# A change to a kernel

A Trainium2 kernel in raw Bass. Each change is traced through the code before it is run; then its result is given, and at the end why.

## The inputs

From the reference program:

~~~python
kernel_name = 'mk_gnn_resnorm_d4_gnn_r8_887f20'
~~~

The reference program's inputs, by name, type and shape:

~~~text
x: float32 [1250, 1024]
src: int32 [21250]
dst: int32 [21250]
L0_gnn_qmask: float32 [50, 60, 2]
L0_gnn_W1: float32 [1024, 512]
L0_gnn_b1: float32 [512]
L0_gnn_gate_w: float32 [4, 1024, 1]
L0_gnn_gate_b: float32 [4, 1]
L1_gnn_W_self0: float32 [1024, 1024]
L1_gnn_W_neigh0: float32 [1024, 1024]
L1_gnn_b0: float32 [1024]
L1_gnn_W_self1: float32 [1024, 1024]
L1_gnn_W_neigh1: float32 [1024, 1024]
L1_gnn_b1: float32 [1024]
L2_gnn_W: float32 [1024, 1024]
L2_gnn_a: float32 [1, 2048]
L3_gnn_W: float32 [1024, 1024]
L3_gnn_b: float32 [1024]
~~~

## The kernel

This version passes the check below. Parts that the changes do not touch are left out, as marked.

~~~python
import numpy as np
import concourse.bass as bass
from concourse import mybir
from contextlib import ExitStack
from dataclasses import dataclass
from itertools import accumulate
N, D, E = 1250, 1024, 21250
T = 125
NT = N // T
# ... lines 10 to 28 stand in the diff
X0_AT = [2 * k for k in range(8)]
X_FROM = 16
X_UNITS = 64
X_AT = [X_FROM + u * (NC - X_FROM) // X_UNITS for u in range(X_UNITS)]
X_END = [X_AT[8 * n + 7] for n in range(8)]
@dataclass
# ... lines 35 to 41 left out
class Waiter:
    def __init__(self, eng):
        self.eng, self.seen = eng, {}
    def wait_ge(self, sem, v):
        if v > self.seen.get(id(sem), 0):
            self.eng.wait_ge(sem, v)
            self.seen[id(sem)] = v
# ... lines 49 to 71 left out
def numbered(*kinds):
    at = [j for j, job in enumerate(JOBS) if job.kind in kinds]
    return at, {j: i for i, j in enumerate(at)}
# ... lines 75 to 80 left out
for _j, _job in enumerate(JOBS):
    if _job.w >= 0:
        LAST_X[_job.w] = _j
FIRST_X = {h: next(j for j, job in enumerate(JOBS) if job.w == h) for h in LAST_X}
# ... lines 85 to 97 left out
FI = {j: i for i, j in enumerate(FJ)}
PJ = [j for j, job in enumerate(JOBS) if job.kind in ("gate", "att", "kept", "loop") or job.second]
PI = {j: i for i, j in enumerate(PJ)}
J0 = {k: next(j for j, job in enumerate(JOBS) if job.kind == "gate" and job.layer == k) for k in range(4)}
# ... lines 102 to 174 left out
def banks():
    idle, had, held, bank, before = list(range(6)), [None] * 6, {}, {}, {}
    for j, job in enumerate(JOBS):
        if job.kind == "x1":
            b = 4 + j % 2
            bank[j], before[j], had[b] = b, had[b], j
            continue
        b = idle.pop(0)
        bank[j], before[j] = b, had[b]
        had[b] = j
        if job.kind in ("mean", "self"):
# ... lines 186 to 188 left out
            else:
                idle += [bank[other], b] if JOBS[other].kind == "mean" else [b, bank[other]]
                had[bank[other]] = had[b] = j
        else:
            idle.append(b)
    return bank, before
# ... lines 195 to 197 left out
for _j, _job in enumerate(JOBS):
    if _job.second:
        PARTNER[_j] = next(i for i, o in enumerate(JOBS) if o.kind in ("mean", "self") and o.kind != _job.kind
                           and (o.d, o.half, o.layer) == (_job.d, _job.half, _job.layer))
W2_AT = {}
for _j, _job in enumerate(JOBS):
    if _job.layer == 1 and _job.half == 0 and (_job.kind == "self" or (_job.kind == "z" and _job.d > 3)):
        W2_AT[_j] = len(W2_AT)
def r_uses():
    of, by, n = {}, {}, 0
    for j, job in enumerate(JOBS):
# ... lines 209 to 220 left out
def tail_groups():
    of, all_ = {}, [6 + i % 2 for i in range(3 * NT + 1)]
    amid = {}
    for j, job in enumerate(JOBS):
# ... lines 225 to 253 left out
    TAIL_AT.setdefault(tail_turn(_j), []).append(_j)
AMID_AT = {tail_turn(j) + 1: j for j in AMID}
TAIL_FIRST = {j for j in FJ if finishes(j) == 1 or finishes(j) == 0 and j + 3 < LAST_GATE}
def same_bank_before(i):
    return next((k for k in range(i - 1, -1, -1) if GROUP_BANK[k] == GROUP_BANK[i]), None)
# ... lines 259 to 265 stand in the diff
    AXX = mybir.AxisListType.X
    FMAX = 3.0e38
    def dram(name, shape, dt):
        return nc.dram_tensor(name, shape, dt, kind="Internal").ap()
    a_d = dram("a_d", (NT, 128, NT * T), i16)
    at_d = dram("at_d", (NT, 128, NT * T), i16)
    x_d = [dram(f"x_d{i}", (NT, 128, D), f32) for i in range(3)]
    xT_d = [xT] + [dram(f"xT_d{i}", (NT, 128, 8 * T), f32) for i in range(1, 4)]
# ... lines 274 to 277 left out
    WHALF = [W1]
    for wn, wsf in ((Wn0, Ws0), (Wn1, Ws1)):
        for f in range(2):
            WHALF += [wn[:, f * HW:(f + 1) * HW], wsf[:, f * HW:(f + 1) * HW]]
    for w in (W2, W3):
# ... lines 283 to 285 left out
    with ctx:
        def sb(name, shape, dt, c=None):
            return (c or ctx).enter_context(nc.sbuf_tensor(name, shape, dt))
        def sem(name):
            return ctx.enter_context(nc.semaphore(name))
        te, ve, ac, po, sy = nc.tensor, nc.vector, nc.scalar, nc.gpsimd, nc.sync
# ... lines 292 to 299 left out
        ones = sb("ones", [128, 4], f32)
        half = sb("half", [128, 2 * NT], f32)
# ... lines 302 to 306 left out
        sm = sb("sm", [128, 16], f32)
# ... lines 308 to 316 left out
        bank = [ctx.enter_context(nc.psum_tensor(f"bank{i}", [128, HW], f32)) for i in range(8)]
# ... lines 318 to 321 left out
        GW = sb("GW", [128, 2, D], f32)
# ... lines 323 to 326 left out
        Ml = [sb("Ml0", [T, NT, T], fr)]
        TF = [sb(f"Tt{i}", [128, NT * T], f32) for i in range(2)]
        Tt = [t[0:T, :].rearrange("p (a c) -> p a c", c=T) for t in TF]
        ArF = [sb(f"Ar{i}", [128, NT, T], i16) for i in range(2)]
        Ar = [t[0:T, :, :] for t in ArF]
# ... lines 332 to 341 stand in the diff
        oL = [sb(f"oL{i}", [T, BATCH, T + 1], bf, ca) for i in range(2)]
        zz = sb("zz", [128, HW], bf, ca)
        Af = [sb(f"Af{i}", [T, NT, T], f32, ca) for i in range(2)]
        AF16 = [sb(f"A16{i}", [128, NT, T], i16, ca) for i in range(2)]
        AT16 = [sb(f"AT16{i}", [128, NT, T], i16, ca) for i in range(2)]
        A16 = [t[0:T, :, :] for t in AF16]
        ca.close()
# ... lines 349 to 361 left out
        STG = [ws[0][:], ws[1][:]] + [TF[i // 2][:, (i % 2) * HW:(i % 2) * HW + HW] for i in range(4)] + [u[:] for u in UF] + \
            [GW[:, 1, f * HW:(f + 1) * HW] for f in range(2)] + [XB[:, f * HW:(f + 1) * HW] for f in range(2)]
        d_edge, d_gb, d_b = sem("d_edge"), sem("d_gb"), sem("d_b")
        d_stage = [sem(f"d_stage{i}") for i in range(12)]
        d_xs = [sem(f"d_xs{i}") for i in range(2)]
        d_ar = [sem(f"d_ar{i}") for i in range(2)]
        d_t = [sem(f"d_t{i}") for i in range(2)]
        d_m = [sem(f"d_m{i}") for i in range(3)]
        d_r = [sem(f"d_r{i}") for i in range(4)]
        d_gw = [sem(f"d_gw{i}") for i in range(2)]
        d_yl = [sem(f"d_yl{i}") for i in range(2)]
        d_ul = [sem(f"d_ul{i}") for i in range(2)]
        d_a = [sem(f"d_a{i}") for i in range(2)]
        d_at = [sem(f"d_at{i}") for i in range(2)]
        d_xt = [sem(f"d_xt{i}") for i in range(2)]
        d_xo = [sem(f"d_xo{i}") for i in range(2)]
        d_ol = [sem(f"d_ol{i}") for i in range(2)]
        d_or = [sem(f"d_or{i}") for i in range(2)]
        s_pad, s_p, s_zz = sem("s_pad"), sem("s_p"), sem("s_zz")
        s_pool0, s_flag, s_a16, s_ok, s_ol, s_ch, s_ev = (sem(n) for n in (
            "s_pool0", "s_flag", "s_a16", "s_ok", "s_ol", "s_ch", "s_ev"))
        s_deg, s_rstd = sem("s_deg"), sem("s_rstd")
        s_xh, s_xl, s_wh, s_wl = (sem(n) for n in ("s_xh", "s_xl", "s_wh", "s_wl"))
        s_tanh, s_sum, s_leak, s_exp, s_mul = (sem(n) for n in ("s_tanh", "s_sum", "s_leak", "s_exp", "s_mul"))
        s_mh, s_ml, s_half, s_diag = (sem(n) for n in ("s_mh", "s_ml", "s_half", "s_diag"))
        s_mm, s_ms, s_tt, s_te = (sem(n) for n in ("s_mm", "s_ms", "s_tt", "s_te"))
        s_zh, s_zl, s_g, s_post, s_pq = (sem(n) for n in ("s_zh", "s_zl", "s_g", "s_post", "s_pq"))
# ... lines 389 to 394 stand in the diff
        gS, gP = sem("gS"), sem("gP")
        own = {"v": 0, "a": 0, "p": 0}
        def chain(e, ins):
            own[e] += 1
            ins.then_inc(s_own[e], 1)
        def t_release(q, j):
# ... lines 401 to 403 left out
            if JOBS[j].kind == "att":
                q.wait_ge(s_half, JOBS[j].d + 1)
# ... lines 406 to 426 left out
        def build_over(q):
            q.wait_ge(s_ch, NC)
# ... lines 429 to 489 left out
        def sync_program(_):
            q = Waiter(sy)
            def stage(g):
                h, k = divmod(g, 8)
                stage_free(q, g)
                sy.dma_start(STG[staging(g)], WHALF[h][k * 128:(k + 1) * 128, :]).then_inc(d_stage[staging(g)], 16)
# ... lines 496 to 510 left out
            def load_r(i, src):
                r_release(q, i - 4)
                sy.dma_start(RF[i % 4][:], src).then_inc(d_r[i % 4], 16)
            def load(j):
                job = JOBS[j]
                if job.kind in ("x1", "z", "self"):
# ... lines 517 to 527 left out
                    sy.dma_start(xs[i % 2][:], src.rearrange("p (k n) -> p k n", k=8)).then_inc(d_xs[i % 2], 16)
                    return
                if job.kind == "mean" and job.d == 0:
                    f, l = job.half, job.layer - 1
                    prev = next((o for o in range(j - 1, -1, -1) if JOBS[o].second), None)
                    load_bias((b0, bb1)[l][f * HW:(f + 1) * HW], prev)
                if job.kind == "loop" and job.d == 0:
                    prev = next(o for o in range(j - 1, -1, -1) if o in PI)
                    load_bias(b3[job.half * HW:(job.half + 1) * HW], prev)
                if job.kind == "gate" and job.d == 5 and job.layer < 2:
                    load_gate(job.layer + 2)
                if job.kind == "kept":
                    t_release(q, T_BEFORE[j])
                    m_stored(q, ATT[job.d])
                    sy.dma_start(TF[t_slot(j)][:], m_d[job.d]).then_inc(d_t[t_slot(j)], 16)
# ... lines 543 to 558 left out
                sy.dma_start(ArF[i % 2][:], src).then_inc(d_ar[i % 2], 16)
            def store_left(d):
                q.wait_ge(s_pu, d + 1)
                q.wait_ge(d_ul[d % 2], 16 * (d // 2))
                sy.dma_start(ul_d[d], UF[d % 2][:]).then_inc(d_ul[d % 2], 16)
            def late(j):
                job = JOBS[j]
                if j == LAST_GATE + 2:
                    q.wait_ge(s_post, PI[J0[3]])
                    for i in range(2):
                        sy.dma_start(GW[:, i, :], a2[0:1, i * D:(i + 1) * D].partition_broadcast(128)
                                     .rearrange("p o c -> p (o c)")).then_inc(d_gw[i], 16)
                if j in W2_AT:
# ... lines 572 to 574 left out
                    sy.dma_start(RF[i % 4][:], W2[k * 128:(k + 1) * 128, h * HW:(h + 1) * HW]).then_inc(d_r[i % 4], 16)
                    return
                if j + 2 < NJ and JOBS[j + 2].kind == "att":
                    o = j + 2
                    q.wait_ge(s_mul, mul_done(o))
                    sy.dma_start(m_d[JOBS[o].d], T3[t_slot(o)]).then_inc(d_m[JOBS[o].d % 3], 16)
# ... lines 581 to 598 left out
            def result(j):
# ... lines 600 to 604 left out
                sy.dma_start(o[0:120, :], r[0:120, :]).then_inc(d_or[0], 16)
                sy.dma_start(o[120:T, :], r[120:T, :]).then_inc(d_or[1], 16)
            def store_x1(d):
                q.wait_ge(s_g, d + 1)
                q.wait_ge(d_yl[d % 2], 16 * (d // 2))
                sy.dma_start(yl_d[d], GF[:, d, :]).then_inc(d_yl[d % 2], 16)
            def store_counts(b):
                q.wait_ge(s_a16, b + 1)
                q.wait_ge(d_a[b % 2], 16 * (b // 2))
                sy.dma_start(a_d[b].rearrange("p (a c) -> p a c", c=T), AF16[b % 2][:]).then_inc(d_a[b % 2], 16)
                q.wait_ge(s_te, at_group(b, 2) + 1)
# ... lines 616 to 622 stand in the diff
            load(1)
            sy.dma_start(GB[:], gb.rearrange("k o -> o k").partition_broadcast(128).rearrange("p o k -> p (o k)")) \
                .then_inc(d_gb, 16)
            load_bias(b1, None)
            load_gate(0)
            load_gate(1)
# ... lines 629 to 654 left out
        def tensor_program(_):
            q = Waiter(te)
            big = {}
            def x_part(j, k, upper=True):
                job, i = JOBS[j], XI[j]
                o = bank[BANK[j]][0:T, :]
# ... lines 661 to 668 left out
                if upper:
                    te.matmul(o, xh[i % 2][:, k, :], wh[s][:], start=(k == 0), stop=False)
                te.matmul(o, xh[i % 2][:, k, :], wl[s][:], start=False, stop=False)
                m = te.matmul(o, xl[i % 2][:, k, :], wh[s][:], start=False, stop=(k == 7))
                if k == 7:
                    m.then_inc(s_mm, 1)
            def x0_upper(k):
                q.wait_ge(s_xh, 1)
                q.wait_ge(s_wh, k + 1)
                te.matmul(bank[BANK[0]][0:T, :], xh[0][:, k, :], wh[k][:], start=(k == 0), stop=False)
# ... lines 679 to 683 left out
            def attention_row(j):
# ... lines 685 to 691 left out
                te.transpose(bank[b][0:T, 0:T], PQ[0][1][:, d:d + 1].to_broadcast([T, T]), ident[0:T, 0:T]) \
                    .then_inc(s_tt, 1)
            def at_part(b, n):
# ... lines 695 to 699 left out
                for k in range(u, w):
                    m = te.transpose(bank[6 + i % 2][0:T, (k - u) * T:(k - u + 1) * T], Af[b % 2][:, k, :],
# ... lines 702 to 730 left out
            def build():
                q.wait_ge(s_pool0, 3)
                q.wait_ge(s_zz, 1)
                q.wait_ge(s_flag, 1)
                te.matmul(bank[7][0:1, 0:1], sm[0:T, 1:2], ones[0:T, 0:1], start=True, stop=True).then_inc(s_row, 1)
                q.wait_ge(s_flag, 2)
# ... lines 737 to 757 left out
                with nc.body("pe_general", valid_engines=[te.engine]):
                    te.sem_inc(gP, 1)
                    for t in range(NT):
                        for b in range(3 * t, 3 * t + 3):
                            zeroed(b, False)
                            w = NT * (BLOCK[b][1] - BLOCK[b][0])
                            with te.Fori(0, NC) as c:
                                te.wait_ge(gS, 2)
                                te.sem_clear(gS)
                                te.matmul(bank[b % 4][0:T, 0:w], oL[0][:, 0, 0:T], oK[0][:, 0:w], start=False,
# ... lines 768 to 776 left out
                    te.br("pe_counted")
# ... lines 778 to 785 left out
            def m_product(j):
                job, i = JOBS[j], MI[j] % 3
                o = bank[BANK[j]][0:T, :]
# ... lines 789 to 792 left out
                for n, s in enumerate(order):
# ... lines 794 to 798 left out
                    te.matmul(o, Mh[i][:, s, :], zh, start=(n == 0), stop=False)
                    if full:
                        te.matmul(o, Mh[i][:, s, :], zl, start=False, stop=False)
                        q.wait_ge(s_ml, part)
                        m = te.matmul(o, Ml[i][:, s, :], zh, start=False, stop=(n == NT - 1))
                    else:
                        if s == NT - 1:
                            q.wait_ge(s_ml, part)
                            with te.If(big["v"] > 0):
                                for r in range(NT):
                                    te.matmul(o, Ml[i][:, r, :], z_tile(z + r)[0], start=False, stop=False)
                        m = te.matmul(o, Mh[i][:, s, :], zl, start=False, stop=(s == NT - 1))
# ... lines 811 to 815 left out
            def last_product():
# ... lines 817 to 824 left out
                for n, (u, w) in enumerate(PARTS):
                    o = bank[LAST_BANKS[n]][0:T, u:w]
                    for s in range(NT):
                        zh, zl = z_tile(z + s)
                        te.matmul(o, Mh[i][:, s, :], zh[:, u:w], start=(s == 0), stop=False)
                        if s == NT - 1:
                            with te.If(big["v"] > 0):
                                for r in range(NT):
                                    te.matmul(o, Ml[i][:, r, :], z_tile(z + r)[0][:, u:w], start=False, stop=False)
                        m = te.matmul(o, Mh[i][:, s, :], zl[:, u:w], start=False, stop=(s == NT - 1))
                    m.then_inc(s_part, 1)
            def row_sums(j):
                d = JOBS[j].d
                q.wait_ge(s_half, d + 1)
# ... lines 839 to 848 stand in the diff
                n = 0
                for i, what, b in GROUPS[j]:
                    prev = same_bank_before(i)
                    if prev is not None:
                        q.wait_ge(s_te, prev + 1)
# ... lines 854 to 859 left out
                    if what == "row":
                        q.wait_ge(s_post, PI[j] + 1)
                        col = PQ[(job.layer + 1) % 2][0]
                        te.transpose(bank[b][0:T, 0:T], col[:, job.d:job.d + 1].to_broadcast([T, T]), ident[0:T, 0:T]) \
                            .then_inc(s_tt, 1)
                        continue
                    if what == "wc":
                        q.wait_ge(s_wc, 1)
                        a, g = divmod(job.d, 2)
                        for k in range(4):
                            m = te.transpose(bank[b][:, k * 128:(k + 1) * 128],
                                             WC[:, a, 4 * g + k:4 * g + k + 1].to_broadcast([128, 128]), ident[:, :])
# ... lines 872 to 879 left out
                    for k in range(4):
                        m = te.transpose(bank[b][:, k * T:(k + 1) * T], src[:, (4 * n + k) * 128:(4 * n + k + 1) * 128],
# ... lines 882 to 885 left out
            for j in range(NT - 1, NJ + 3):
# ... lines 887 to 900 left out
                if j == J0[0]:
                    q.wait_ge(s_flag, 3)
                    q.wait_ge(s_g, NT)
                    te.matmul(bank[5][0:1, 0:1], sm[0:T, 3:4], ones[0:T, 0:1], start=True, stop=True).then_inc(s_row, 1)
                if j == J0[0] + 4:
                    q.wait_ge(s_flag, 4)
                    big["v"] = te.value_load(flags[0:1, 1:2], min_val=0, max_val=T)
        def scalar_program(_):
# ... lines 909 to 948 left out
            def tanh(j, blocks):
# ... lines 950 to 953 left out
                q.wait_ge(s_pad, 6)
# ... lines 955 to 978 left out
            def exps(j):
                q.wait_ge(s_leak, JOBS[j].d + 1)
                ac.activation(Tt[t_slot(j)], Tt[t_slot(j)], ACT.Exp, scale=-1.0).then_inc(s_exp, 1)
            def z_upper(i, n, src, scale):
                if scale is None:
                    ac.copy(z_tile(i)[0], src).then_inc(s_zh, 1)
                else:
                    ac.activation(z_tile(i)[0], src, ACT.Copy, scale=scale[:, n:n + 1]).then_inc(s_zh, 1)
            def post(j):
# ... lines 988 to 1001 left out
                elif job.kind in ("att", "kept"):
# ... lines 1003 to 1006 left out
                    ac.activation(U[0], p, ACT.Relu, scale=RS[:, d:d + 1]).then_inc(s_elu, 1)
                    ac.activation(U[1], p, ACT.Exp, scale=RS[:, d:d + 1]).then_inc(s_elu, 1)
            def apply(j):
# ... lines 1010 to 1019 left out
                q.wait_ge(s_pad, 8)
# ... lines 1021 to 1032 left out
                ac.activation(X[:, HW:D], right, ACT.Identity, bias=m[:, 5:6], scale=m[:, 3:4]).then_inc(s_xo, 1)
# ... lines 1034 to 1047 left out
            def tail(j):
# ... lines 1049 to 1051 left out
                for i, what, b in GROUPS[j]:
                    q.wait_ge(s_tt, i + 1)
                    if what == "wc":
                        a, g = divmod(job.d, 2)
                        q.wait_ge(s_w2, 16)
                        ac.copy(GW[:, a, g * HW:(g + 1) * HW], bank[b][:]).then_inc(s_te, 1)
# ... lines 1058 to 1079 left out
            def attention_row(j):
# ... lines 1081 to 1084 left out
                ac.copy(PB[:, JOBS[AMID_AT[j]].d, :], bank[b][0:T, 0:T]).then_inc(s_te, 1)
# ... lines 1086 to 1105 left out
            def counts_whole(t):
# ... lines 1107 to 1109 left out
                q.wait_ge(s_pad, 2)
                ac.copy(A16[t % 2], Af[t % 2][:]).then_inc(s_a16, 1)
            def counts_turned(t):
                for n, (u, w) in enumerate(COLS3):
# ... lines 1114 to 1117 left out
                    q.wait_ge(s_pad, 4)
                    ac.activation(AT16[t % 2][0:T, u:w, :], bank[6 + i % 2][0:T, 0:(w - u) * T]
                                  .rearrange("p (a c) -> p a c", c=T), ACT.Copy, accum_out=DEG3[:, t, n:n + 1]).then_inc(s_te, 1)
            ac.dma_start(ei[:, 1, :], ed).then_inc(d_edge, 16)
# ... lines 1122 to 1128 left out
            for t in range(NT):
# ... lines 1130 to 1135 left out
                if t == 1:
                    q.wait_ge(s_pad, 4)
                    slab_split(q, 5)
                    for i in range(2):
                        ac.copy(TF[i][96:128, :], zz[96:128, 0:1].to_broadcast([32, NT * T])).then_inc(s_pad, 1)
# ... lines 1141 to 1197 left out
        def vector_program(_):
            q = Waiter(ve)
            big = {}
            def mine():
                q.wait_ge(s_own["v"], own["v"])
# ... lines 1203 to 1206 left out
            def second(j):
                job = JOBS[j]
                if job.kind in ("x1", "z", "self"):
# ... lines 1210 to 1215 left out
                    ve.tensor_tensor(xl[i % 2][:], xs[i % 2][:], xh[i % 2][:].bitcast(f32), ALU.subtract).then_inc(s_xl, 1)
# ... lines 1217 to 1219 left out
                if job.kind in ("mean", "loop"):
                    M = Ar[AI[j] % 2]
                    with ve.If(big["v"] > 0):
                        ve.tensor_tensor(Ml[i % 3][:], M[:], Mh[i % 3][:].bitcast(f32), ALU.subtract).then_inc(s_ml, 1)
                    with ve.Else():
                        ve.sem_inc(s_ml, 1)
                else:
                    M = Tt[t_slot(j)]
                    ve.tensor_tensor(Ml[i % 3][:], M[:], Mh[i % 3][:].bitcast(f32), ALU.subtract).then_inc(s_ml, 1)
            def second_part(j, part):
                i, blocks = MI[j], blocks_of(j, part)
                q.wait_ge(s_mh, m_done(j) - (part == EARLY))
                ve.tensor_tensor(Ml[i % 3][:, blocks, :], Tt[t_slot(j)][:, blocks, :],
                                 Mh[i % 3][:, blocks, :].bitcast(f32), ALU.subtract).then_inc(s_ml, 1)
            def times(j, part=None):
# ... lines 1235 to 1237 left out
                if job.kind == "gate":
                    q.wait_ge(s_tanh, e_early(j) if part == EARLY else e_done(j))
                    ve.tensor_tensor(t[:, blocks, :], t[:, blocks, :], Ar[a % 2][:, blocks, :], ALU.mult).then_inc(s_mul, 1)
                else:
                    q.wait_ge(s_exp, job.d + 1)
                    ve.scalar_tensor_tensor(t, t, FMAX, Ar[a % 2][:], ALU.min, ALU.mult).then_inc(s_mul, 1)
# ... lines 1244 to 1252 left out
            def leak(j):
                t = Tt[t_slot(j)]
                q.wait_ge(s_sum, JOBS[j].d + 1)
                ve.scalar_tensor_tensor(t, t, 0.1, t, ALU.mult, ALU.max).then_inc(s_leak, 1)
            def row_scale(j):
                d = JOBS[j].d
                q.wait_ge(s_row, 2 + d + 1)
# ... lines 1260 to 1268 left out
            def z_lower(i, n, src, scale):
                zh, zl = z_tile(i)
                q.wait_ge(s_zh, i + 1)
                if scale is None:
                    ve.tensor_tensor(zl, src, zh.bitcast(f32), ALU.subtract).then_inc(s_zl, 1)
                else:
                    ve.scalar_tensor_tensor(zl, src, scale[:, n:n + 1], zh.bitcast(f32), ALU.mult,
                                            ALU.subtract).then_inc(s_zl, 1)
            def gates(i, src, slot, last):
# ... lines 1278 to 1281 left out
                ve.tensor_tensor_reduce(out=GS[:, 0:HW], in0=src, in1=GW[0:T, slot, HW:D], scale=1.0, scalar=0.0,
                                        op0=ALU.mult, op1=ALU.add, accum_out=PQ[slot][1][:, n:n + 1]).then_inc(s_q, 1)
# ... lines 1284 to 1293 left out
            def stats(j, right):
# ... lines 1295 to 1303 left out
                ve.tensor_scalar(m[:, 2:3], m[:, 1:2], 1e-5, None, ALU.add).then_inc(s_post, 1)
            def apply_right(j):
                d, r = JOBS[j].d, R[R_OF[j][0] % 4]
                q.wait_ge(s_rstd, FI[j] + 1)
                ve.tensor_scalar(r, r, mv[:, d, 3:4], mv[:, d, 5:6], ALU.mult, ALU.add).then_inc(s_xr, 1)
            def last_post():
# ... lines 1310 to 1327 left out
                ve.tensor_scalar(m[:, 2:3], m[:, 1:2], 1e-5, None, ALU.add).then_inc(s_post, 1)
# ... lines 1329 to 1336 left out
                ve.tensor_scalar(m[:, 5:6], m[:, 0:1], m[:, 3:4], -1.0, ALU.mult, ALU.mult).then_inc(s_rstd, 1)
                apply_right(j)
            def after_apply(j):
# ... lines 1340 to 1350 left out
                ve.tensor_tensor_reduce(out=GS[:], in0=XO[i % 2][:], in1=GW[0:T, 1, :], scale=1.0, scalar=0.0,
                                        op0=ALU.mult, op1=ALU.add, accum_out=PQ[0][0][:, d:d + 1]).then_inc(s_pq, 1)
            def post(j):
# ... lines 1354 to 1360 left out
                elif job.kind == "gate":
# ... lines 1362 to 1365 left out
                    ve.scalar_tensor_tensor(G[:, d, :], p, DIS[:, d:d + 1], G[:, d, :], ALU.mult, ALU.add).then_inc(s_g, 1)
# ... lines 1367 to 1379 left out
                elif job.kind in ("mean", "self"):
# ... lines 1381 to 1392 left out
                    if job.layer == 1:
                        ve.tensor_tensor(u, u, ps, ALU.add).then_inc(s_post, 1)
# ... lines 1395 to 1399 left out
                    if job.half == 0:
                        ve.tensor_tensor(G[:, d, :], u, R[r % 4], ALU.add).then_inc(s_post, 1)
                    else:
                        chain("v", ve.tensor_tensor(R[r % 4], u, R[r % 4], ALU.add))
                        stats(j, R[r % 4])
                elif job.kind in ("att", "kept"):
# ... lines 1406 to 1409 left out
                    chain("v", ve.scalar_tensor_tensor(U[0], U[1], 1.0, U[0], ALU.min, ALU.add))
# ... lines 1411 to 1414 left out
                    ins = ve.scalar_tensor_tensor(o, U[0], -1.0, R[r % 4], ALU.add, ALU.add)
# ... lines 1416 to 1420 left out
                elif job.kind == "loop":
# ... lines 1422 to 1429 left out
                    chain("v", ve.scalar_tensor_tensor(u, p, D3[:, d:d + 1], B[0:T, :], ALU.mult, ALU.add))
# ... lines 1431 to 1434 left out
                    ins = ve.scalar_tensor_tensor(o, u, 0.0, R[r % 4], ALU.max, ALU.add)
                    if f == 0:
# ... lines 1437 to 1440 left out
                        else:
                            for n, (a, b) in enumerate(PARTS):
# ... lines 1443 to 1446 left out
            def w2_step(j):
# ... lines 1448 to 1452 left out
                for i in range(2):
                    q.wait_ge(d_gw[i], 16 * 3)
                    mine()
                    ins = ve.tensor_tensor_reduce(out=GS2[:], in0=RF[r % 4][:], in1=GW[:, i, h * HW:(h + 1) * HW], scale=1.0, scalar=0.0,
                                                  op0=ALU.mult, op1=ALU.add, accum_out=WP[:, h, i, k:k + 1])
# ... lines 1458 to 1461 left out
                if g == 15:
                    q.wait_ge(s_w2, g + 1)
                    mine()
                    ve.tensor_tensor(WC[:], WP[:, 0, :, :], WP[:, 1, :, :], ALU.add).then_inc(s_wc, 1)
            def x1_post(d):
# ... lines 1467 to 1472 left out
                ve.tensor_tensor(G[:, d, :], bank[BANK[d]][0:T, :], B[0:T, :], ALU.add).then_inc(s_g, 1)
                q.wait_ge(s_g, d + 1)
                gates(d, G[:, d, :], 0, s_p)
            def large():
                mine()
                chain("v", ve.reduce_max(sm[0:T, 2:3], DEG[:], AXX))
                mine()
                ve.tensor_scalar(sm[0:T, 3:4], sm[0:T, 2:3], 4096.0, None, ALU.is_gt).then_inc(s_flag, 1)
            def large_known():
                q.wait_ge(s_row, 2)
                ve.tensor_copy(flags[0:1, 1:2], bank[5][0:1, 0:1]).then_inc(s_flag, 1)
                q.wait_ge(s_flag, 4)
# ... lines 1485 to 1514 stand in the diff
            def low_part(i):
                if i >= 2:
# ... lines 1517 to 1523 stand in the diff
                    q.wait_ge(s_ch, c - RING + 1)
                n = NT * (WIN[c][1] + 1 - WIN[c][0])
                ve.tensor_scalar(oK[c % RING][:, 0:n], iot[:, 0:n], kb[:, c:c + 1], None, ALU.is_equal).then_inc(s_ok, 1)
            def build():
                q.wait_ge(s_flag, 2)
                v = ve.value_load(flags[0:1, 0:1], min_val=0, max_val=T)
                before, mark = dict(q.seen), dict(own)
                with ve.If(v < 1):
                    for c in range(HEAD, NC):
# ... lines 1533 to 1538 left out
                        for n in range(NT - 1):
                            if c == X_AT[8 * n] - 8 if n < 8 else c == NC - 8:
# ... lines 1541 to 1545 left out
                            degrees(0, 5)
                        if c in (150, 155, 160):
                            d = (150, 155, 160).index(c)
                            z_lower(d, d, G[:, d, :], DIS)
                after, q.seen = q.seen, before
                own.update(mark)
# ... lines 1552 to 1557 stand in the diff
                    for t in range(NT):
                        for b in range(3 * t, 3 * t + 3):
                            w = NT * (BLOCK[b][1] - BLOCK[b][0])
# ... lines 1561 to 1569 stand in the diff
                        if t < 7:
                            x1_post(t)
                        if t == 5:
                            degrees(0, 5)
                        if t == 8:
                            for d in range(3):
# ... lines 1576 to 1589 left out
            def degrees(u, w):
                q.wait_ge(s_te, at_group(w - 1, 2) + 1)
                chain("v", ve.reduce_sum(DEG[:, u:w], DEG3[:, u:w, :], AXX))
                mine()
                chain("v", ve.tensor_scalar(DD[:, 0, u:w], DEG[:, u:w], 1.0, None, ALU.max))
                chain("v", ve.tensor_scalar(DD[:, 1, u:w], DEG[:, u:w], 1.0, None, ALU.add))
# ... lines 1596 to 1655 left out
        def gpsimd_program(_):
            q = Waiter(po)
            def mine():
                q.wait_ge(s_own["p"], own["p"])
            def rsqrt(o, v, tmp, exponent):
                chain("p", po.tensor_tensor(o, v, exponent, ALU.pow))
                mine()
                chain("p", po.tensor_tensor(tmp, o, o, ALU.mult))
                mine()
                chain("p", po.tensor_tensor(tmp, tmp, v, ALU.mult))
                mine()
                chain("p", po.tensor_scalar(tmp, tmp, -0.5, 1.5, ALU.mult, ALU.add))
                mine()
                return po.tensor_tensor(o, o, tmp, ALU.mult)
            def ahead(j):
# ... lines 1671 to 1676 left out
                if job.layer == 1:
# ... lines 1678 to 1680 left out
                    po.tensor_tensor(UF[d % 2][:], RF[r[0] % 4][:], RF[r[1] % 4][:], ALU.add).then_inc(s_pu, 1)
                else:
                    q.wait_ge(s_zl, 3 * NT + d + 1)
                    q.wait_ge(s_post, PI[j] + 1)
                    po.tensor_tensor(G[:, d, :], R[r[0] % 4], G[:, d, :], ALU.add).then_inc(s_pu, 1)
            def second(j):
# ... lines 1687 to 1690 left out
                s = GW[0:T, d % 2, 0:5 * T].rearrange("p (a c) -> p a c", c=T)
                q.wait_ge(s_mul, mul_done(j))
                if d >= 2:
                    q.wait_ge(s_row, 2 + d - 1)
                chain("p", po.tensor_tensor(s, t[:, 0:5, :], t[:, 5:10, :], ALU.add))
# ... lines 1696 to 1702 stand in the diff
                i = FI[j]
                m = mv[:, JOBS[j].d, :]
                if i >= NT:
                    q.wait_ge(s_xo, i - NT + 1)
                q.wait_ge(s_post, PI[j] + 1)
                if j == NJ - 1:
                    po.tensor_tensor(m[:, 3:4], m[:, 2:3], half[0:T, 0:1], ALU.pow).then_inc(s_root, 1)
                    return
                chain("p", rsqrt(m[:, 3:4], m[:, 2:3], m[:, 4:5], half[0:T, 0:1]))
                mine()
                po.tensor_scalar(m[:, 5:6], m[:, 0:1], m[:, 3:4], -1.0, ALU.mult, ALU.mult).then_inc(s_rstd, 1)
            def rsqrt_degrees(u, w, n):
# ... lines 1715 to 1721 stand in the diff
            po.affine_select(out=ident[:], in_=ident[:], compare_op=ALU.not_equal, fill=1.0, base=0,
# ... lines 1723 to 1732 stand in the diff
                for i in FIRST_AT.get(j, []):
                    second(i)
                if j == J0[0]:
                    build_over(q)
                    q.wait_ge(s_deg, 4)
                    for i, t in enumerate(XF):
                        po.memset(t[96:128, :], 0.0).then_inc(s_pad, 1)
                        q.wait_ge(s_pad, 7 + i)
# ... lines 1741 to 1749 left out
_OUTS = [((N, D), "float32")]
def kernel(**inputs):
    import numpy as _np
    import concourse.bacc as _bacc
    from concourse import mybir as _mybir
    from concourse.bass_utils import run_bass_kernel_spmd as _run
# ... lines 1756 to 1769 stand in the diff
        "W2": get["L2_gnn_W"], "a2": get["L2_gnn_a"], "W3": get["L3_gnn_W"], "b3": get["L3_gnn_b"],
    }
    args, named = [], {}
    for name, a in arrays.items():
        a = _np.ascontiguousarray(a)
# ... lines 1775 to 1777 left out
    gnn_program(nc, *args, o)
    r = _run(nc, [named], core_ids=[0])
    return r.results[0]["out_0"]
~~~

## The check

Each version is built for the chip and then run in the instruction-level simulator with its race detector on. The run must end, and the outputs must be finite and agree with the reference within bounds. A version can fail by a data race, a semaphore race, a deadlock, NaN or inf, wrong values, a read of memory that it has not written, or a refusal by the build. The simulator fills memory that was never written with NaN and refuses most reads of bytes that still belong to an earlier tile.

## Change 1, to the kernel above

~~~diff
--- before.py
+++ after.py
@@ -10,19 +10,21 @@
 NC = E // T
 HW = 512
 PER = E // N
-MARGIN = 250
+REACH = 18
 RING = 8
 BATCH = 10
 HEAD = 4
 HINT = 30
 PAIRS = (T + 1) // 2
+ZERO = NT * REACH
+WHOLE = 12582912.0
 NSLOT = 8
 PARTS = ((0, HW // 2), (HW // 2, HW))
 CUTS = ((0, 42), (42, 84), (84, 125))
 BLOCK = [(T * b + u, T * b + w) for b in range(NT) for u, w in CUTS]
 NB = len(BLOCK)
 KEYS = 42 * NT
-WIN = [(max(0, (T * c - MARGIN) // PER), min(N - 1, (T * c + T - 1 + MARGIN) // PER)) for c in range(NC)]
+WIN = [(round((T * c + T // 2) / PER) - REACH, round((T * c + T // 2) / PER) + REACH) for c in range(NC)]
 SPAN = [[b for b in range(NB) if BLOCK[b][0] <= hi and lo < BLOCK[b][1]] for lo, hi in WIN]
 C_FIRST = [min(c for c in range(NC) if b in SPAN[c]) for b in range(NB)]
 C_LAST = [max(c for c in range(NC) if b in SPAN[c]) for b in range(NB)]
@@ -259,7 +261,7 @@
 STORES = [j for j in range(NJ) if any(w not in ("row", "rows", "wc") for _, w, _ in GROUPS[j])]
 WC_GROUPS = [i for j in range(NJ) for i, w, _ in GROUPS[j] if w == "wc"]
 STORE = {j: i for i, j in enumerate(STORES)}
-def gnn_program(nc, xT, x, es, ed, win, W1, b1, gw, gb, Ws0, Wn0, b0, Ws1, Wn1, bb1, W2, a2, W3, b3, out):
+def gnn_program(nc, xT, x, es, ed, W1, b1, gw, gb, Ws0, Wn0, b0, Ws1, Wn1, bb1, W2, a2, W3, b3, out):
     f32, fr, bf, f16 = mybir.dt.float32, mybir.dt.float32r, mybir.dt.bfloat16, mybir.dt.float16
     i16, i32 = mybir.dt.int16, mybir.dt.int32
     ALU, ACT = mybir.AluOpType, mybir.ActivationFunctionType
@@ -332,10 +334,7 @@
         PB = sb("PB", [T, NT, T], f32)
         ca = ExitStack()
         ei = sb("ei", [T, 2, NC], i32, ca)
-        ef = sb("ef", [T, 2, NC], f32, ca)
-        wn_ = sb("wn_", [T, 3, NC], i16, ca)
-        wt = sb("wt", [T, 2, NC], f32, ca)
-        hi, lo, key, kb = (sb(n, [T, NC], f32, ca) for n in ("hi", "lo", "key", "kb"))
+        mid, off, hi, lo, key, kb = (sb(n, [T, NC], f32, ca) for n in ("mid", "off", "hi", "lo", "key", "kb"))
         lo16 = sb("lo16", [T, NC, 2], f16, ca)
         iot = sb("iot", [T, KEYS], f16, ca)
         oK = [sb(f"oK{i}", [T, KEYS], bf, ca) for i in range(RING)]
@@ -389,6 +388,7 @@
         s_xr = sem("s_xr")
         s_xo, s_relu, s_rs, s_elu, s_w2, s_wc = (sem(n) for n in ("s_xo", "s_relu", "s_rs", "s_elu", "s_w2", "s_wc"))
         s_row, s_q, s_pu = (sem(n) for n in ("s_row", "s_q", "s_pu"))
+        s_whole = sem("s_whole")
         s_part = sem("s_part")
         s_root = sem("s_root")
         s_own = {n: sem(f"s_own_{n}") for n in ("v", "a", "p")}
@@ -616,7 +616,6 @@
                 q.wait_ge(d_at[b % 2], 16 * (b // 2))
                 sy.dma_start(at_d[b].rearrange("p (a c) -> p a c", c=T), AT16[b % 2][:]).then_inc(d_at[b % 2], 16)
             sy.dma_start(ei[:, 0, :], es).then_inc(d_edge, 16)
-            sy.dma_start(wn_[:], win.rearrange("p (a c) -> p a c", a=3)).then_inc(d_edge, 16)
             load(0)
             for g in range(8):
                 stage(g)
@@ -839,10 +838,8 @@
                 if d >= 2:
                     q.wait_ge(s_rs, d - 1)
                 q.wait_ge(s_te, 3 * NT + 1 + len(AMID) + sum(1 for o in range(j) for _ in GROUPS[o]))
-                for c in range(2):
-                    m = te.matmul(bank[6 + d % 2][0:T, 0:1], GW[0:T, d % 2, c * T:(c + 1) * T], ones[0:T, 0:1],
-                                  start=(c == 0), stop=(c == 1))
-                m.then_inc(s_row, 1)
+                te.matmul(bank[6 + d % 2][0:T, 0:1], GW[0:T, d % 2, 0:T], ones[0:T, 0:1], start=True, stop=True) \
+                    .then_inc(s_row, 1)
             def tail(j):
                 job = JOBS[j]
                 f = finishes(j)
@@ -1485,30 +1482,31 @@
                 big["v"] = ve.value_load(flags[0:1, 1:2], min_val=0, max_val=T)
             def prologue():
                 ve.memset(zz[:], 0.0).then_inc(s_zz, 1)
-                q.wait_ge(d_edge, 48)
-                chain("v", ve.tensor_copy(ef[:], ei[:]))
-                mine()
-                chain("v", ve.tensor_tensor(wt[:, 0, :], wn_[:, 0, :], ef[:, 1, :], ALU.subtract))
-                chain("v", ve.tensor_tensor(wt[:, 1, :], ef[:, 1, :], wn_[:, 1, :], ALU.subtract))
-                mine()
-                chain("v", ve.reduce_max(sm[0:T, 0:1], wt[:].rearrange("p a c -> p (a c)"), AXX))
-                mine()
-                ve.tensor_scalar(sm[0:T, 1:2], sm[0:T, 0:1], 0.0, None, ALU.is_gt).then_inc(s_flag, 1)
-                chain("v", ve.tensor_scalar(hi[:], ef[:, 0, :], 1.0 / T, -62.0 / T, ALU.mult, ALU.add))
-                mine()
-                chain("v", ve.tensor_scalar(lo[:], hi[:], 12582912.0, None, ALU.add))
-                mine()
-                chain("v", ve.tensor_scalar(hi[:], lo[:], -12582912.0, None, ALU.add))
+                for t in AF16 + AT16:
+                    ve.memset(t[96:128, :, :], 0.0).then_inc(s_pad, 1)
+                q.wait_ge(s_pool0, 1)
+                chain("v", ve.tensor_scalar(mid[:], iot[:, ZERO:ZERO + NC], float(T) / PER, float(T // 2) / PER, ALU.mult,
+                                            ALU.add))
+                mine()
+                chain("v", ve.tensor_scalar(mid[:], mid[:], WHOLE, -WHOLE, ALU.add, ALU.add))
+                mine()
+                q.wait_ge(d_edge, 32)
+                chain("v", ve.tensor_tensor(off[:], ei[:, 1, :], mid[:], ALU.subtract))
+                mine()
+                chain("v", ve.tensor_tensor_reduce(out=key[:], in0=off[:], in1=off[:], scale=1.0, scalar=0.0, op0=ALU.mult,
+                                                   op1=ALU.max, accum_out=sm[0:T, 0:1]))
+                mine()
+                ve.tensor_scalar(sm[0:T, 1:2], sm[0:T, 0:1], REACH * REACH + 0.5, None, ALU.is_gt).then_inc(s_flag, 1)
+                chain("v", ve.tensor_scalar(hi[:], ei[:, 0, :], 1.0 / T, -62.0 / T, ALU.mult, ALU.add))
+                mine()
+                chain("v", ve.tensor_scalar(hi[:], hi[:], WHOLE, -WHOLE, ALU.add, ALU.add))
                 mine()
                 q.wait_ge(s_row, 1)
                 ve.tensor_copy(flags[0:1, 0:1], bank[7][0:1, 0:1]).then_inc(s_flag, 1)
-                chain("v", ve.scalar_tensor_tensor(lo[:], hi[:], -float(T), ef[:, 0, :], ALU.mult, ALU.add))
-                chain("v", ve.scalar_tensor_tensor(key[:], ef[:, 1, :], float(NT), hi[:], ALU.mult, ALU.add))
-                mine()
-                chain("v", ve.tensor_copy(lo16[:], lo[:].unsqueeze(2).to_broadcast([T, NC, 2])))
-                chain("v", ve.tensor_tensor(kb[:], key[:], wn_[:, 2, :], ALU.subtract))
-                mine()
-                q.wait_ge(s_pool0, 1)
+                chain("v", ve.scalar_tensor_tensor(lo16[:], hi[:].unsqueeze(2).to_broadcast([T, NC, 2]), -float(T),
+                                                   ei[:, 0, :].unsqueeze(2).to_broadcast([T, NC, 2]), ALU.mult, ALU.add))
+                chain("v", ve.scalar_tensor_tensor(kb[:], off[:], float(NT), hi[:], ALU.mult, ALU.add))
+                mine()
                 low_part(0)
                 for c in range(HEAD):
                     key_part(c)
@@ -1517,7 +1515,7 @@
                     q.wait_ge(s_ch, BATCH * (i - 1))
                 ve.tensor_tensor(oL[i % 2][:].rearrange("p c (l k) -> p c l k", k=2),
                                  lo16[:, BATCH * i:BATCH * (i + 1), :].unsqueeze(2).to_broadcast([T, BATCH, PAIRS, 2]),
-                                 iot[:, 0:2 * PAIRS].rearrange("p (l k) -> p l k", k=2).unsqueeze(1)
+                                 iot[:, ZERO:ZERO + 2 * PAIRS].rearrange("p (l k) -> p l k", k=2).unsqueeze(1)
                                  .to_broadcast([T, BATCH, PAIRS, 2]), ALU.is_equal).then_inc(s_ol, 1)
             def key_part(c):
                 if c >= RING:
@@ -1552,6 +1550,9 @@
                 with ve.Else():
                     q.wait_ge(s_ol, 1)
                     q.wait_ge(s_ok, HEAD)
+                    ve.scalar_tensor_tensor(lo[:], hi[:], -float(T), ei[:, 0, :], ALU.mult, ALU.add).then_inc(s_whole, 1)
+                    ve.scalar_tensor_tensor(key[:], ei[:, 1, :], float(NT), hi[:], ALU.mult, ALU.add).then_inc(s_whole, 1)
+                    ve.wait_ge(s_whole, 2)
                     for g in range(8):
                         slab(g)
                     second(0)
@@ -1561,9 +1562,9 @@
                             with ve.Fori(0, NC) as c:
                                 ve.wait_ge(gP, 1)
                                 ve.sem_clear(gP)
-                                ve.tensor_scalar(oL[0][:, 0, 0:T], iot[:, 0:T], lo[:, bass.ds(c, 1)], None,
+                                ve.tensor_scalar(oL[0][:, 0, 0:T], iot[:, ZERO:ZERO + T], lo[:, bass.ds(c, 1)], None,
                                                  ALU.is_equal).then_inc(gS, 1)
-                                ve.tensor_scalar(oK[0][:, 0:w], iot[:, 0:w], float(NT * BLOCK[b][0]), key[:, bass.ds(c, 1)],
+                                ve.tensor_scalar(oK[0][:, 0:w], iot[:, 0:w], float(NT * BLOCK[b][0] + ZERO), key[:, bass.ds(c, 1)],
                                                  ALU.add, ALU.is_equal).then_inc(gS, 1)
                         if t < 8:
                             second(t + 1)
@@ -1696,7 +1697,9 @@
                 mine()
                 chain("p", po.tensor_tensor(s[:, 0:2, :], s[:, 0:2, :], s[:, 2:4, :], ALU.add))
                 mine()
-                po.tensor_tensor(s[:, 0, :], s[:, 0, :], s[:, 4, :], ALU.add).then_inc(s_half, 1)
+                chain("p", po.tensor_tensor(s[:, 0, :], s[:, 0, :], s[:, 4, :], ALU.add))
+                mine()
+                po.tensor_tensor(s[:, 0, :], s[:, 0, :], s[:, 1, :], ALU.add).then_inc(s_half, 1)
             def soon(j):
                 if finishes(j) is None:
                     return
@@ -1715,7 +1718,7 @@
                 q.wait_ge(s_deg, n)
                 rsqrt(DR[:, :, u:w], DD[:, :, u:w], DT[:, :, u:w], half[0:T, :].rearrange("p (a c) -> p a c", a=2)[:, :, u:w]) \
                     .then_inc(s_deg, 1)
-            po.iota(iot[:], [[1, KEYS]], base=0, channel_multiplier=0, allow_small_or_imprecise_dtypes=True) \
+            po.iota(iot[:], [[1, KEYS]], base=-ZERO, channel_multiplier=0, allow_small_or_imprecise_dtypes=True) \
                 .then_inc(s_pool0, 1)
             chain("p", po.memset(ident[:], 0.0))
             mine()
@@ -1723,10 +1726,6 @@
                              pattern=[[-1, 128]], channel_multiplier=1).then_inc(s_pool0, 1)
             po.memset(ones[:], 1.0).then_inc(s_pool0, 1)
             chain("p", po.memset(half[:], -0.5))
-            mine()
-            for i, t in enumerate(AF16 + AT16):
-                po.memset(t[96:128, :, :], 0.0).then_inc(s_pad, 1)
-                q.wait_ge(s_pad, i + 1)
             rsqrt_degrees(0, 5, 1)
             rsqrt_degrees(5, NT, 3)
             for j in range(NT - 1, NJ + 3):
@@ -1756,14 +1755,11 @@
     nc = _bacc.Bacc("TRN2", target_bir_lowering=False, num_devices=1, dynamic_dma_scratch_size=4096)
     get = {k: _np.asarray(v) for k, v in inputs.items()}
     x = get["x"]
-    win = _np.array([[lo for lo, hi in WIN], [hi for lo, hi in WIN], [NT * lo for lo, hi in WIN]], _np.int16)
-    win = _np.tile(win.reshape(1, 3 * NC), (T, 1))
     arrays = {
         "xT": x.reshape(NT, T, 8, 128).transpose(0, 3, 2, 1).reshape(NT, 128, 8 * T),
         "x": _np.pad(x, ((0, 3), (0, 0))),
         "es": get["src"].reshape(NC, T).T,
         "ed": get["dst"].reshape(NC, T).T,
-        "win": win,
         "W1": get["L0_gnn_W1"], "b1": get["L0_gnn_b1"], "gw": get["L0_gnn_gate_w"], "gb": get["L0_gnn_gate_b"],
         "Ws0": get["L1_gnn_W_self0"], "Wn0": get["L1_gnn_W_neigh0"], "b0": get["L1_gnn_b0"],
         "Ws1": get["L1_gnn_W_self1"], "Wn1": get["L1_gnn_W_neigh1"], "bb1": get["L1_gnn_b1"],
~~~

### Trace

1. The hunks in order.
- Constants: `REACH = 18`, `ZERO = 180`, `WHOLE`; `WIN` becomes an unclipped window of 37 nodes, which feeds `SPAN`, `C_FIRST`, `C_LAST`.
- Signature, sync program and host code: `win`, `wn_` and one `d_edge` DMA go.
- Allocations: `ef`, `wn_`, `wt` go; `mid`, `off` come. New semaphore `s_whole`.
- `row_sums`: one matmul over `GW[.., 0:T]` in place of two; banks 6 and 7, `s_row`.
- `prologue`: the four pad memsets (`s_pad`) move here; new `mid`, `off`, `key`, `sm`, `hi`, `lo16`, `kb`; waits on `s_pool0`, `d_edge`.
- `low_part`: `iot` is read from `ZERO`.
- General branch: `lo` and `key` are written there under `s_whole`; `iot` offsets change.
- GpSimd `second`: one more add before `s_half`.
- `iota` base becomes `-ZERO`.
- GpSimd loses a `mine()`, the four memsets and the waits `q.wait_ge(s_pad, i + 1)`.

2. Constants. NC = 170, PER = 17, KEYS = 420. WIN[0]: round(62/17) = 4, window (-14, 22). WIN[85]: 10687/17 = 628.6, so 629, window (611, 647). WIN[169]: 21187/17 = 1246.3, so 1246, window (1228, 1264). `n = NT * 37 = 370`, within 420. `iot[:, 180:350]` and `iot[:, 180:306]` also fit, and `oL` has T + 1 = 126 = 2·PAIRS columns.

3. Keys. `iot[i] = i - 180`, exact in f16. `kb = 10·off + hi` matches at i = 10·(off + 18) + hi = 10·(dst − WIN lo) + hi, which is the old column meaning. Does the on-chip `mid` equal Python's `round`? The fraction of (125c + 62)/17 is k/17, at least 1/34 from one half, so fp32 rounding cannot flip it. In the general branch `iot + 10·BLOCK + ZERO` gives i + 10·BLOCK again. The fast branch's matmuls, which slice `oK` by `WIN`, are left out (lines 702 to 730), so the handling of a negative lower edge is not shown. A 37-node window touches at most two blocks of 41 or 42 nodes, so the four banks `b % 4` suffice.

4. Flag. `sm[:,0] = max(off²)` is compared with 324.5, so the flag is set exactly when |off| > 18. Both branches compute the same counts, so the data only choose the branch. `tensor_tensor_reduce` with `accum_out` has SBUF f32 operands, all starting at partition 0. `key` serves as scratch here and is rewritten in the Else branch; the `mine()` calls that follow the reduce order the two writes.

5. `d_edge`. Two DMAs remain, `es` on sync and `ed` on scalar, and 32 is the full count of both. The first read of `ei` follows `q.wait_ge(d_edge, 32)`. Closed.

6. Vector chain. `mid`, `off`, `key`/`sm`, `hi` each have `mine()` between write and read. `lo16` and `kb` read `hi` after a `mine()`, and `low_part(0)` follows the last `mine()`. `iot` is read after `q.wait_ge(s_pool0, 1)`, and `iota` is the first incrementer. In the Else branch `ve.wait_ge(s_whole, 2)` covers both writes before the loops read `lo` and `key`. `lo` is no longer read in the fast path, since `lo16` is formed from `hi` and `ei`. The int32 `ei` is a tensor input that VectorE converts; values stay below 1250. `lo16` is written from three-dimensional patterns and holds 0 to 124.

7. Row sums. After the first add `s` has five blocks; then s0 += s2, s1 += s3; s0 += s4; now s0 += s1 with a `mine()` between. The single matmul over columns 0:T then sums all ten blocks, as the two accumulating matmuls did. `s_half` and `s_row` still rise once per d, and `row_sums` waits `s_half >= d + 1` on the last add. Closed.

8. `s_pad`, increments 1 to 4. Before, GpSimd waited after each memset, so value 2 meant that `AF16[0]` and `AF16[1]` were padded. Now four VectorE memsets increment back to back with no wait between them. ScalarE waits `q.wait_ge(s_pad, 2)` in `counts_whole` and `q.wait_ge(s_pad, 4)` in `counts_turned`. Can other increments meet value 2? All four come from one engine. The Trainium skill, "PSUM — Partial Sum Buffer", says the VectorE queue is strict FIFO and that an increment attached to an engine instruction fires on its completion; it does not state VectorE's completion order outright. ScalarE itself writes only partitions 0:T, which overlap the pad rows 96 to 124. The same pattern, several chained increments on `s_own["v"]`, always waits for the full count, so it gives no further evidence. However, `counts_whole` reads `Af`, which depends on `s_ch` and hence on `s_ok`, incremented by `key_part` after several `mine()` calls. Those waits cover later VectorE instructions on a FIFO queue, long after the memsets.

9. `s_pad`, increments 5 to 8. ScalarE adds 5 and 6 after `q.wait_ge(s_pad, 4)`. GpSimd adds 7 at `j == J0[0]`, after `build_over(q)` and `q.wait_ge(s_deg, 4)`, then waits 7 and 8. Its removed waits covered only 1 to 4. `s_deg` 4 follows `degrees` of the last tiles, which waits on `s_te` from ScalarE's `counts_turned`, later than its copies at t == 1. That ordering is unchanged.

10. The removed `mine()`. The code was `chain("p", po.memset(half[:], -0.5))`, `mine()`, the pads. Now the memset is followed directly by `rsqrt_degrees(0, 5, 1)`. Its hunk shows `q.wait_ge(s_deg, n)` and then `rsqrt(...)` with `half[0:T, :]` as exponent; line 1714 is the def and line 1715 of the old file stands in the diff, so the body is printed whole and has no `mine()`. The first instruction of `rsqrt` is `po.tensor_tensor(o, v, exponent, ALU.pow)`, which reads `half` before its own `mine()`.

11. Does `s_deg >= 1` order the memset before that read? VectorE increments it in `degrees(0, 5)`, which depends on `s_te`, on TensorE and on `s_pool0 >= 3`. Value 3 comes from `po.memset(ones[:], 1.0)`, issued before the `half` memset. The `half` memset increments only `s_own["p"]`, and only GpSimd's `mine()` waits on it. The earlier `mine()` after the `ident` memset waited for value 1; the `half` memset is value 2, first waited inside `rsqrt`, after the pow. No semaphore links the write to the read. The Trainium skill, "GPSIMD Engine Reference", warns that consecutive Pool instructions are not a barrier between cores and that completion gates only what waits on the semaphore. Here each core reads its own partitions, so silicon would probably give right values, but write and read of `half` stand with no wait between them, on every schedule.

12. Weighing. Values, shapes and counts close in steps 2 to 7; `s_pad` in step 8 is a slight semaphore risk. The unordered pair is `po.memset(half[:], -0.5)` and the pow in `rsqrt_degrees(0, 5, 1)`, reached in both branches. The forecast is a data race on `half` in SBUF, unless the detector counts same-queue order on GpSimd as ordering.

Verdict before the run: it fails with a data race (chance of passing: 22 in 100).

### Result

The version failed with a data race.

~~~text
RaceCondition: Single-core race (core 0)
READ(half) without proper synchronization with prior op WRITE(half) which is Pool instruction #10, but this READ is only synchronized with Pool instructions through #9.
Prior Instruction I-16765 :  PL Memset out=[dt.float32@half_set:[[20, 128], [1, 20]]] mode=Const constant=3204448256  update:S[s_own_p]++1
Current Instruction I-16767 :  PL TensorTensor wait:S[s_deg]>=1 out=[dt.float32@DD1_set:[[20, 125], [10, 2], [1, 5]]] in=[dt.float32@DD0_set:[[20, 125], [10, 2], [1, 5]], dt.float32@half_set:[[20, 125], [10, 2], [1, 5]]] op=AluOpType.pow  update:S[s_own_p]++1
  F
~~~

## Trying a fix

Steps 10 to 12 found this fault: the prior Memset, Pool instruction #10 (I-16765), writes `half` and updates only `s_own_p`; the pow, I-16767, waits only `s_deg` >= 1, which covers Pool through #9. The deleted `mine()` must return before that read.

~~~diff
--- before.py
+++ after.py
@@ -1727,4 +1727,5 @@
             po.memset(ones[:], 1.0).then_inc(s_pool0, 1)
             chain("p", po.memset(half[:], -0.5))
+            mine()
             rsqrt_degrees(0, 5, 1)
             rsqrt_degrees(5, NT, 3)
~~~

The restored `mine()` waits for `s_own_p` at 2, the count that the `half` memset brings, so both degree passes and the later powers read it after it is complete. It adds no increment, so no other count moves; the `half` memset that brings the count to 2 is issued before the wait, so no deadlock arises. What remains is a fault hidden behind this one: values through the left-out lines that use `WIN` with a negative edge, or the partial `s_pad` waits. Both look unlikely. Chance of passing: 89 in 100.

The patched version passed the check.

The run confirms the cause and the restored line for the check; the patched version was not run on a chip. The patch cures the fault: the `pow` now waits for the write of `half`. It gives up one line of the change, the removal of `mine()`, while the pad memsets stay on VectorE. It shows no failure from the negative window edge or the partial `s_pad` waits, and for the check no other printed place needs mending.

## Why change 1 failed

The rule comes from the message: queue order on Pool does not order a write before a later read. A wait or an explicit drain must cover the write. The Trainium skill, "GPSIMD Engine Reference", likewise says completion gates only what waits on the semaphore. Before the change, the `mine()` ahead of the pad memsets supplied that wait.

Harm on a chip is not settled (not run). That page's stale read needs a different core as writer, and both operands of `half` start at partition 0, so the same core writes and reads each partition.

The trace in hindsight. Steps 10 and 11 decided it, and they hold: step 10 found the lost `mine()`, and step 11 found that the wait on `s_deg` reaches back no further than the `ones` memset.

The result settles step 12's doubt: the detector does not count GpSimd queue order as ordering. The patched version keeps the four unwaited `s_pad` increments of step 8 and the negative window edge of step 3, so neither fails the check; this says nothing about the chip. For step 8's doubt, an increment that a wait did not count is safe when it is ordered after the wait, or after the increments that the wait counted; it races only when it is ordered after neither.

Step 3 rested on left-out matmuls, and steps 9 and 11 on the left-out `s_deg` increment in `degrees`. Step 11's "silicon would probably give right values" is a guess, not run.

To carry over. When a wait leaves the GpSimd queue, alone or with a block that moves, such as the `mine()` in front of it, list the writes and reads that it covered and find the next instruction that reads or overwrites each buffer written, or overwrites each buffer read. Where GpSimd itself has no wait, drain or barrier in between, a wait on another engine's semaphore covers the GpSimd compute instructions only up to the last one whose increment the other engine waited for, directly or through further engines.
